# Adjacency counts stored as integer bytes under the FP8 view, with the aggregation scales adjusted for both layers

A Trainium2 kernel in raw Bass, reviewed for correctness before it was run.

## The reference

~~~python
import numpy as np
import jax
import jax.numpy as jnp
def _softmax(x, axis=-1):
    return jax.nn.softmax(x, axis=axis)
def _gelu(x):
    return jax.nn.gelu(x, approximate=True)
def _silu(x):
    return jax.nn.silu(x)
def _sigmoid(x):
    return jax.nn.sigmoid(x)
def _layernorm(x, axis=-1, eps=1e-05):
    m = jnp.mean(x, axis=axis, keepdims=True)
    v = jnp.var(x, axis=axis, keepdims=True)
    return (x - m) / jnp.sqrt(v + eps)
def _scatter_add(tgt, idx, src, axis=0):
    return tgt.at[idx].add(src)
def _segment_sum(src, seg, n):
    return jax.ops.segment_sum(src, seg, n)
kernel_name = 'mk_gnn_preln_d1_gnn_r8_5a9f36'
def setup_inputs(seed: int=0):
    np.random.seed(seed)
    _w = jnp.asarray
    def _rec_inputs():
        import jax
        import jax.numpy as jnp
        _gk = jax.random.key(seed)
        x = -0.000202 + 1 * jax.random.normal(jax.random.fold_in(_gk, 1), (6250, 64), jnp.float32)
        src = jax.random.randint(jax.random.fold_in(_gk, 2), (200000,), 0, 6250, jnp.int32)
        dst = jax.random.randint(jax.random.fold_in(_gk, 3), (200000,), 0, 6250, jnp.int32)
        _o = jnp.argsort(dst, stable=True)
        src = src[_o]
        dst = dst[_o]
        return (x, src, dst)
    x, src, dst = _rec_inputs()
    def _L0_gnn_setup():
        import jax, jax.numpy as jnp
        import numpy as np
        N_NODES = 12500
        N_EDGES = 200000
        D = 64
        def _ngcf_conv(x, W1, W2, src, dst, n_nodes):
            ones = jnp.ones(src.shape[0], dtype=x.dtype)
            deg_out = jnp.clip(jax.ops.segment_sum(ones, src, num_segments=n_nodes), 1.0)
            deg_in = jnp.clip(jax.ops.segment_sum(ones, dst, num_segments=n_nodes), 1.0)
            norm = jax.lax.rsqrt(deg_out[src] * deg_in[dst])
            h_src = x[src]
            h_dst = x[dst]
            msg = (h_src @ W1 + h_src * h_dst @ W2) * norm[:, None]
            agg = jax.ops.segment_sum(msg, dst, num_segments=n_nodes)
            return x @ W1 + agg
        key = jax.random.key(seed)
        ks = jax.random.split(key, 8)
        s = 1.0 / np.sqrt(D)
        return {'x': jax.random.normal(ks[0], (N_NODES, D), dtype=jnp.float32), 'edge_src': jax.random.randint(ks[1], (N_EDGES,), 0, N_NODES, dtype=jnp.int32), 'edge_dst': jax.random.randint(ks[2], (N_EDGES,), 0, N_NODES, dtype=jnp.int32), 'W1_1': jax.random.normal(ks[3], (D, D), dtype=jnp.float32) * s, 'W2_1': jax.random.normal(ks[4], (D, D), dtype=jnp.float32) * s, 'W1_2': jax.random.normal(ks[5], (D, D), dtype=jnp.float32) * s, 'W2_2': jax.random.normal(ks[6], (D, D), dtype=jnp.float32) * s}
    _L0_gnn_all = _L0_gnn_setup()
    _L0_gnn_in = {k: v for k, v in _L0_gnn_all.items() if k in ('W1_1', 'W2_1', 'W1_2', 'W2_2')}
    del _L0_gnn_all
    return {'x': x, 'src': src, 'dst': dst, 'L0_gnn_W1_1': _L0_gnn_in['W1_1'], 'L0_gnn_W2_1': _L0_gnn_in['W2_1'], 'L0_gnn_W1_2': _L0_gnn_in['W1_2'], 'L0_gnn_W2_2': _L0_gnn_in['W2_2']}
def reference(x, src, dst, L0_gnn_W1_1, L0_gnn_W2_1, L0_gnn_W1_2, L0_gnn_W2_2):
    import jax
    import jax.numpy as jnp
    def _L0_gnn_ref(x, edge_src, edge_dst, W1_1, W2_1, W1_2, W2_2):
        import jax, jax.numpy as jnp
        import numpy as np
        N_NODES = 12500
        N_EDGES = 200000
        D = 64
        def _ngcf_conv(x, W1, W2, src, dst, n_nodes):
            ones = jnp.ones(src.shape[0], dtype=x.dtype)
            deg_out = jnp.clip(jax.ops.segment_sum(ones, src, num_segments=n_nodes), 1.0)
            deg_in = jnp.clip(jax.ops.segment_sum(ones, dst, num_segments=n_nodes), 1.0)
            norm = jax.lax.rsqrt(deg_out[src] * deg_in[dst])
            h_src = x[src]
            h_dst = x[dst]
            msg = (h_src @ W1 + h_src * h_dst @ W2) * norm[:, None]
            agg = jax.ops.segment_sum(msg, dst, num_segments=n_nodes)
            return x @ W1 + agg
        n = x.shape[0]
        h = _ngcf_conv(x, W1_1, W2_1, edge_src, edge_dst, n)
        h = jax.nn.relu(h)
        h = _ngcf_conv(h, W1_2, W2_2, edge_src, edge_dst, n)
        return h
    h = jnp.maximum(_layernorm(x, axis=-1), 0.0)
    x = x + _L0_gnn_ref(h, src, dst, L0_gnn_W1_1, L0_gnn_W2_1, L0_gnn_W1_2, L0_gnn_W2_2)
    return x
_drawn_inputs = setup_inputs
def setup_inputs(seed=0):
    import zlib
    import numpy as np
    out = dict(_drawn_inputs(seed))
    spreads = {}
    factors = {}
    for name, (base, spread) in spreads.items():
        noise = np.random.default_rng([zlib.crc32(name.encode()), seed]).standard_normal(out[name].shape)
        drawn = base * np.exp(spread * noise) if base else spread * noise
        out[name] = jnp.asarray(drawn.astype(out[name].dtype))
    for name, factor in factors.items():
        out[name] = (out[name] * factor).astype(out[name].dtype)
    return out
~~~

## The kernel before

This version passed the check below.

Parts that the change does not touch are left out, as marked.

~~~python
from contextlib import ExitStack
import numpy as np
import concourse.bass as bass
from concourse import mybir
ACT = mybir.ActivationFunctionType
ALU = mybir.AluOpType
AX = mybir.AxisListType
BF16 = mybir.dt.bfloat16
FP16 = mybir.dt.float16
FP8 = mybir.dt.float8e4
F32 = mybir.dt.float32
I16 = mybir.dt.int16
I32 = mybir.dt.int32
N, E, F = 6250, 200000, 64
T = 49
NP = T * 128
HU, HUNITS = 48, 33
HC = HU * HUNITS
HK = 8
HL, HH = 64, 2 * T
H0_AT = HUNITS - 3
SB = 4
HB = (HUNITS + 1) // 2
HW = HU * HL + HK * (HH + 1)
HR = 2 * (HU + HK)
HPC = 3
D = 3
CH = T + 1
WC = D * CH
W = 2088
GW = 168
GD = GW * D
NG = 13
WG = 17
WP = WG * 128
SLOTS, XS = 128, 144
CHUNKS, SUP = 1600, 40
EP = CHUNKS * 128 + 256
FAR = 1 << 20
KEY0 = 256
KM = 8192
PROJECT_AT = (2, 3, 5)
S2E = 10
UW = 28
NB = 3
G1S = 4096.0
RES = NG - 1 - NB
EPS = 1e-05
def group_windows(g):
    return min(GW, W - g * GW)
def tiles_done(g):
    return T if g == NG - 1 else GD * (g + 1) // 128
def host_arrays(x, src, dst, w11, w21, w12, w22):
    x = np.asarray(x)
    src, dst = np.asarray(src), np.asarray(dst)
    sd = np.zeros((EP, 2), np.int32)
    sd[:, 0], sd[:, 1] = np.arange(EP) % 128, FAR
    sd[:E, 0], sd[:E, 1] = src, dst
    dl = np.full((CHUNKS, 128), FAR, np.int32)
    dl.reshape(-1)[:E] = dst
    sh = np.full((128, HC), 1 << 14, np.int32)
    sh.reshape(-1)[:E] = src
    t = np.full((2 * HB, HU, 128), 1 << 14, np.int32)
    t[:HUNITS] = sh.T.reshape(HUNITS, HU, 128)
    st = np.zeros((HB, 128, 128), np.int32)
    st[:, :2 * HU] = t.reshape(HB, 2 * HU, 128)
    st[:, 2 * HU:HR] = t[:, HU - HK:].reshape(HB, 2 * HK, 128)
    st[:, HR] = HL
    st = np.ascontiguousarray(st.transpose(1, 0, 2)).reshape(128, HB * 128)
    xr = np.zeros((NP, F), x.dtype)
    xr[:N] = x
    xt = np.zeros((F, NP), x.dtype)
    xt[:, :N] = x.T
    a, b = np.asarray(w11), np.asarray(w21)
    ws = [np.concatenate([a, a], 0), np.concatenate([b, b], 0)]
    ws += [np.concatenate([np.asarray(a), np.asarray(b)], 0) for a, b in ((w11, w21), (w12, w22))]
    return {
        "sd": sd, "dl": dl, "lastc": np.ascontiguousarray(dl[:, 127].reshape(SUP, SUP)),
        "lasts": np.ascontiguousarray(dl[SUP - 1::SUP, 127].reshape(1, SUP)), "srch": sh, "srct": st,
        "xr": np.ascontiguousarray(xr.reshape(T, 128, F).transpose(1, 0, 2)).reshape(128, T * F),
        "xt": xt, "w": np.ascontiguousarray(np.concatenate(ws, 1)),
        "cst": constants(), "gr": positions(),
    }
C_ID, C_DM, C_Q = 0, 128, 320
C_X = C_Q + WG
C_G = C_X + 1
C_END = C_G + NG
def constants():
    c = np.zeros((128, C_END), np.float32)
    c[:, C_ID:C_ID + 128] = np.eye(128)
    for m in range(HL):
        c[m, C_DM + HL + m] += 0.5
        c[(m - 1) % HL, C_DM + HL + m] += -0.5 if m else 0.5
    c[:, C_Q:C_Q + WG] = D * (128 * np.arange(WG)[None, :] + np.arange(128)[:, None])
    c[:, C_X] = SLOTS + np.arange(128) % (XS - SLOTS)
    c[:, C_G:C_G + NG] = GD * np.arange(NG)
    return c
def positions():
    x = np.concatenate([np.tile(np.arange(HL) + 0.5, HU), np.tile(np.arange(HH + 1) - 0.5, HK)])
    x = x.astype(np.float32).view(np.uint32) >> 16
    return (x[0::2] | x[1::2] << 16).astype(np.uint32).view(np.int32).reshape(1, HW // 2)
class Count:
    def __init__(self, sem):
        self.sem, self.n = sem, 0
    def up(self, instruction):
        instruction.then_inc(self.sem, 1)
        self.n += 1
        return self.n
SEQ = list(range(RES, NG - 1)) + list(range(RES)) + [NG - 1]
ORDER = [(1, g) for g in range(NG)] + [(2, g) for g in SEQ]
AT = {x: i for i, x in enumerate(ORDER)}
KNOWN = tiles_done(NG - 4)
EVICTIONS = W // 6
HALVES = ((0, 25), (25, T))
PARTS = ((0, 9), (9, WG))
PC = HC // HPC
LB = 3
SEGMENTS = [(t, min(t + 8, KNOWN)) for t in range(0, KNOWN, 8)]
# ... lines 119 to 133 left out
def windows_until(n):
    return UW * min(n, 6 * (NG - 1)) + 24 * max(0, n - 6 * (NG - 1))
def evictions_until(g):
    return min(28 * (g + 1), EVICTIONS)
# ... lines 138 to 144 left out
def build(nc, sd, dl, lastc, lasts, srch, srct, xr, xt, w, cst, gr, out):
    ctx = ExitStack()
    def sb(name, shape, dt):
        return ctx.enter_context(nc.sbuf_tensor(name, shape, dt))
    def sem(name):
        return ctx.enter_context(nc.semaphore(name))
    def scratch(name, shape, dt):
        return nc.dram_tensor(name, shape, dt, kind="Internal").ap()
# ... lines 153 to 159 left out
    C = sb("C", [128, C_END], F32)
# ... lines 161 to 164 left out
    AB = sb("AB", [128, NB * CH * GD], FP8)
    AL = sb("AL", [128, CH * D * group_windows(NG - 1)], FP8)
    lo_t = sb("lo_t", [128, WP], BF16)
    key_t = sb("key_t", [128, WP], BF16)
    oh_lo = sb("oh_lo", [128, 2, UW * 128], BF16)
    oh_hi = sb("oh_hi", [128, 2, UW * WC], BF16)
    hT = sb("hT", [128, NP], F32)
    rows = sb("rows", [128, T, F], F32)
    gq = sb("gq", [128, T, 2 * F], FP16)
    oh_hi_flat = oh_hi[:, :, :].rearrange("p b x -> p (b x)")
    oh_lo_flat = oh_lo[:, :, :].rearrange("p b x -> p (b x)")
    gqs = {1: gq[:, :, :],
           2: oh_hi_flat[:, 0:T * 2 * F].bitcast(FP16).rearrange("p (t f) -> p t f", f=2 * F)}
    ep = sb("ep", [128, 5, 2, GD], F32)
    dinv, Tt, Vt, Yt, xo = (ep[:, j] for j in range(5))
    sm = sb("sm", [128, 1024], F32)
    i1 = sb("i1", [128, 3, WG], I32)
# ... lines 182 to 210 left out
    PS = ctx.enter_context(nc.psum_tensor("PS", [128, 8 * 512], F32))
    def bank(b, n=1):
        return PS[:, 512 * b:512 * (b + n)]
    at = [0]
    def lay(n, dt, size):
        v = AB[:, at[0]:at[0] + n * size].bitcast(dt)
        at[0] += n * size
        assert at[0] <= NB * CH * GD
# ... lines 219 to 225 left out
    key_q = lay(WP, BF16, 2)
    hi_h = lay(HC, BF16, 2)
    oh_s = lay(SB * HW, FP8, 1).rearrange("p (b x) -> p b x", b=SB)
    lot = lay(HB * 128, BF16, 2)
    keys = AL[0:1, 0:4 * WP].bitcast(F32)
    s_i = hT[:, 0:HC].bitcast(I32)
    lot_i = hT[:, HC:HC + HB * 128].bitcast(I32)
    s_16, lot_16 = (hT[:, a:a + n // 2].bitcast(I16) for a, n in ((4000, HC), (5000, HB * 128)))
    grid = ep[:, :, :, :].rearrange("p a b d -> p (a b d)").bitcast(BF16)[:, 0:2 * HW]
    dst_i = oh_lo[:, 0, 0:2 * (HC + 1)].bitcast(I32)
    not_sorted = oh_lo[:, 1, 0:HC]
    idf = C[:, C_ID:C_ID + 128]
    q3 = C[:, C_Q:C_Q + WG]
# ... lines 239 to 242 left out
    xsq = gq[:, :, :].rearrange("p t f -> p (t f)").bitcast(F32).rearrange("p (t f) -> p t f", f=F)
    rf, ri = row[:, :], row[:, :].bitcast(I32)
    r2w = r2.rearrange("p (w n) -> p w n", n=SUP)
    r3w = r3.rearrange("p (w n) -> p w n", n=128)
# ... lines 247 to 271 left out
    v_key, v_top, v_w8, v_e8, v_off = (sem(f"v_{x}") for x in ("key", "top", "w8", "e8", "off"))
    v_degi, v_dinv, v_counts, v_dego, v_dro = (sem(f"v_{x}") for x in ("degi", "dinv", "counts", "dego", "dro"))
    v_rows, v_gq, v_xoh, v_t, v_u, v_o = (sem(f"v_{x}") for x in ("rows", "gq", "xoh", "t", "u", "o"))
    v_gm, v_two, v_sc, v_chk, v_bad, v_flag = (sem(f"v_{x}") for x in ("gm", "two", "sc", "chk", "bad", "flag"))
    a_oh, a_sq, a_root, a_tr, a_a, a_gq = (sem(f"a_{x}") for x in ("oh", "sq", "root", "tr", "a", "gq"))
    a_y, a_e, a_g = (sem(f"a_{x}") for x in ("y", "e", "g"))
# ... lines 278 to 280 left out
    NORM, TABLES, TRANSPOSES = 2, 6, 6 + 13
# ... lines 282 to 300 left out
    def a_buf(g):
        if g == NG - 1:
            return AL[:, :]
        return AB[:, (g % NB) * CH * GD:(g % NB + 1) * CH * GD]
    def a_rows(g):
        return a_buf(g).rearrange("p (s d) -> p s d", s=CH)
    def unit_lo(g, k):
        n = unit_windows(g)
        return oh_lo[:, (HUNITS + 6 * g + k) % 2, 0:n * 128].rearrange("p (w s c) -> p w s c", s=128, c=2)
    def unit_hi(g, k, n=None):
        n = n or unit_windows(g)
        return oh_hi[:, (HUNITS + 6 * g + k) % 2, 0:n * WC].rearrange("p (w s c) -> p w s c", s=WC, c=2)
    def acc(layer, g):
        return bank(4 + AT[layer, g] % 2)
    def sync(e):
# ... lines 316 to 323 left out
        def load_group(layer, g):
# ... lines 325 to 330 left out
            elif i >= NG + 2:
                e.wait_ge(v_u, NG + 3 * (i - 1 - NG))
            e.dma_start(dinv[0:m, b, 0:n], dinv_dram[:, g * GD:g * GD + n].to_broadcast([m, n])).then_inc(s_dinv[b], 16)
            if layer == 2:
                k = i - NG
# ... lines 336 to 396 left out
        e.wait_ge(p_a, W)
        e.dma_start(dst_i, bass.AP(tensor=dl.tensor, offset=0, ap=[[HC, 128], [1, HC + 1]])).then_inc(s_dst, 16)
        keep_features(2, tiles_done(NG - 2), T, s_gt[1])
        load_group(2, SEQ[0])
# ... lines 401 to 440 left out
    def vector(e):
# ... lines 442 to 481 left out
        def search(k, part):
# ... lines 483 to 496 left out
            elif k == 1:
                e.wait_ge(v_own, own.up(e.scalar_tensor_tensor(chunk[:, w_], below[0][:, w_], float(SUP), below[1][:, w_],
                                                               ALU.mult, ALU.add)))
                e.tensor_copy(i1[:, 1, w_], chunk[:, w_]).then_inc(v_idx[1], 1)
# ... lines 501 to 507 left out
        def norm_subtract(k):
            t0, t1 = HALVES[k]
            e.tensor_tensor(xc[:, t0:t1, :], xc[:, t0:t1, :], per_node(mean[:, t0:t1], t1 - t0), ALU.subtract).then_inc(v_sub, 1)
        def norm_variance(k):
            t0, t1 = HALVES[k]
            e.wait_ge(a_sq, k + 1)
            return own.up(e.tensor_reduce(var[:, t0:t1], xsq[:, t0:t1, :], AX.X, ALU.add))
        def norm_scale(k):
            t0, t1 = HALVES[k]
            e.scalar_tensor_tensor(xc[:, t0:t1, :], xc[:, t0:t1, :], 0.0, per_node(r_n[:, t0:t1], t1 - t0),
                                   ALU.max, ALU.mult).then_inc(v_norm, 1)
        def table_count(k):
            e.wait_ge(v_own, own.up(e.tensor_scalar(flag, relw, k + 1.0, None, ALU.is_lt)))
# ... lines 521 to 537 left out
        for u in range(HUNITS):
# ... lines 539 to 567 left out
            elif u == 14:
                e.wait_ge(g_row[2][0], 16 * 9)
                e.wait_ge(g_row[2][1], 16 * 8)
                e.wait_ge(v_own, own.up(e.tensor_tensor(relw, gs[:, :, :, 1], per_window(q3, XS), ALU.subtract)))
            elif u == 15:
                e.wait_ge(v_own, own.up(e.tensor_scalar(u_w, gs_16, 127, None, ALU.bitwise_and)))
                e.wait_ge(v_own, summed)
                e.tensor_scalar(var, var, 1.0 / F, EPS, ALU.mult, ALU.add).then_inc(v_var, 1)
            elif u == 16:
                e.wait_ge(v_own, own.up(e.tensor_copy(lo_q, u_16)))
                e.wait_ge(v_own, own.up(e.tensor_scalar(flag, relw, float(D), -float(KEY0), ALU.is_lt, ALU.mult)))
            elif u == 17:
                e.wait_ge(v_own, own.up(e.tensor_tensor(key_w, flag[:, :, 0:128], relw[:, :, 0:128], ALU.add)))
            elif u == 18:
                e.wait_ge(v_own, add_up(le[:, 2 * WG:3 * WG], flag, XS))
                e.wait_ge(v_own, own.up(e.tensor_scalar(le[:, 2 * WG:3 * WG], le[:, 2 * WG:3 * WG], -1.0 / KEY0, None, ALU.mult)))
                own.up(e.tensor_reduce(bad[:, 1:2], le[:, 2 * WG:3 * WG], AX.X, ALU.max))
                e.scalar_tensor_tensor(key, le[:, 2 * WG:3 * WG], float(KM), q3, ALU.mult, ALU.add).then_inc(v_key, 1)
            elif u == 19:
                e.wait_ge(v_own, own.up(e.tensor_scalar(u_w, gs_16, 5, -4, ALU.logical_shift_right, ALU.bitwise_and)))
            elif u == 20:
                e.tensor_tensor(key_w, key_w, u_w, ALU.add).then_inc(v_tab, 1)
            elif u == 21:
                e.wait_ge(s_key[2], 16)
                e.max(top[0:1, :], keys).then_inc(v_top, 1)
            elif u == 23:
                e.wait_ge(v_var, 1)
# ... lines 595 to 611 left out
            elif u == 31:
                e.wait_ge(g_x8[1], 16)
                e.wait_ge(v_own, own.up(e.tensor_tensor(rel8, sd8[:, 1:2], q8, ALU.subtract)))
                e.wait_ge(v_own, own.up(e.tensor_scalar(late, rel8, float(D), float(FAR), ALU.is_ge, ALU.mult)))
                e.wait_ge(v_own, own.up(e.tensor_tensor(dst8, sd8[:, 1:2], late, ALU.add)))
                e.tensor_tensor(off8, dst8.to_broadcast([128, NG]), C[:, C_G:C_G + NG], ALU.subtract).then_inc(v_off, 1)
            elif u == 32:
                d3 = deg_i.rearrange("p (w j) -> p w j", j=D)
                l3 = le.rearrange("p (j w) -> p j w", w=WG)
                own.up(e.tensor_copy(d3[:, :, 0], l3[:, 0, :]))
                for j in range(1, D):
                    made = own.up(e.tensor_tensor(d3[:, :, j], l3[:, j, :], l3[:, j - 1, :], ALU.subtract))
                e.wait_ge(v_own, made)
                e.tensor_scalar(deg_i, deg_i, 1.0, None, ALU.max).then_inc(v_degi, 1)
                e.wait_ge(v_degi, 1)
            hist_one_hots(u)
# ... lines 628 to 633 left out
                                pairs(lo_t[:, w0:w0 + n], n, 128), ALU.is_equal).then_inc(v_oh, 1)
            def high():
                e.tensor_tensor(hi[:, :, 0:D * T, :], ik2.unsqueeze(1).to_broadcast([128, n // 2, D * T, 2]),
                                pairs(key_t[:, w0:w0 + n], n, D * T), ALU.is_equal).then_inc(v_oh, 1)
            def ones():
                e.memset(unit_hi(g, k, UW)[:, :, D * T:, :], 1.0).then_inc(v_oh, 1)
            if u == 0:
                e.wait_ge(a_tr, TABLES)
                e.wait_ge(g_cst, 3)
                e.wait_ge(p_hu, HUNITS - 2)
                ones()
                high()
                e.wait_ge(p_hu, HUNITS - 1)
                low()
            elif u == 1:
                low()
                e.wait_ge(p_hu, HUNITS)
                ones()
                high()
            else:
                e.wait_ge(p_a, windows_until(u - 1))
                low()
                high()
        def degrees_out_counts():
            e.wait_ge(p_hu, HUNITS)
            e.wait_ge(v_own, own.up(e.tensor_copy(signs[0:HL], bank(5)[0:HL, 0:HH + 1])))
            e.wait_ge(v_own, own.up(e.tensor_tensor(counts[0:HL], signs[0:HL, 1:HH + 1], signs[0:HL, 0:HH], ALU.subtract)))
            e.scalar_tensor_tensor(counts[0:HL], counts[0:HL], 0.5, bank(4)[0:HL, 0:HH], ALU.mult, ALU.add).then_inc(v_counts, 1)
        def degrees_out():
            e.wait_ge(p_hist, 1)
            e.wait_ge(v_own, own.up(e.tensor_copy(deg_o, bank(6)[:, 0:T])))
            e.tensor_scalar(deg_o, deg_o, 1.0, None, ALU.max).then_inc(v_dego, 1)
            e.wait_ge(v_dego, 1)
            rsqrt(r_o, deg_o, T, 3, v_dro)
        def low_half(layer, t0, t1, scale, halves):
            e.wait_ge(a_gq, halves)
            e.scalar_tensor_tensor(gqs[layer][:, t0:t1, F:2 * F], rows[:, t0:t1, :], scale, gqs[layer][:, t0:t1, 0:F],
                                   ALU.mult, ALU.subtract).then_inc(v_gq, 1)
        def first_features(k):
            if k < 4:
                t0, t1 = quarter(k)
                if k == 0:
                    e.wait_ge(p_tr, TRANSPOSES)
                e.tensor_tensor(rows[:, t0:t1, :], rows[:, t0:t1, :], per_node(r_o[:, t0:t1], t1 - t0),
                                ALU.mult).then_inc(v_rows, 1)
            if k:
                low_half(1, *quarter(k - 1), G1S, k)
        def extra_one_hot(layer, g):
            i = AT[layer, g]
            n = group_windows(g) * D
            if i == 0:
                e.wait_ge(v_off, 1)
                e.wait_ge(g_cst, 4)
            if i >= 2:
                e.wait_ge(p_l, i - 1)
            e.tensor_scalar(xoh[:, i % 2, 0:n], io[:, 0:n], off8[:, g:g + 1], None, ALU.is_equal).then_inc(v_xoh, 1)
        def scale_first(g):
            n, b = group_windows(g) * D, g % 2
            e.wait_ge(p_l, g + 1)
            e.wait_ge(s_dinv[b], 16 * (g // 2 + 1))
            if g >= 2:
                e.wait_ge(p_e, g - 1)
            e.scalar_tensor_tensor(Tt[:, b, 0:n], acc(1, g)[:, 0:n], 1.0 / G1S, dinv[:, b, 0:n], ALU.mult,
                                   ALU.mult).then_inc(v_t, 1)
        def product(g):
            n, b = group_windows(g) * D, g % 2
            if g == 0:
                e.wait_ge(s_twice, 16)
            e.wait_ge(v_t, g + 1)
            e.tensor_tensor(Vt[:, b, 0:n], Tt[:, b, 0:n], hT[:, g * GD:g * GD + n], ALU.mult).then_inc(v_u, 1)
        def largest_row():
            e.memset(row[:, 4:132], 1.0).then_inc(v_two, 1)
            e.wait_ge(a_g, tiles_done(NG - 4))
            e.tensor_reduce(gm, row_sums[:, 0:KNOWN], AX.X, ALU.max).then_inc(v_gm, 1)
        def second_scale():
            unit_ = float(1 << 23)
            e.wait_ge(p_sc, 1)
            e.wait_ge(v_own, own.up(e.tensor_reduce(rf[:, 0:1], bank(6)[0:1, 0:128], AX.X, ALU.max)))
            e.wait_ge(v_own, own.up(e.tensor_scalar(ri[:, 1:2], ri[:, 0:1], 0x7F800000, None, ALU.bitwise_and)))
            e.wait_ge(v_own, own.up(e.tensor_scalar(ri[:, 1:2], ri[:, 1:2], 20 * unit_, None, ALU.max)))
            e.tensor_scalar(ri[:, 2:3], ri[:, 1:2], -1.0, (254 + S2E) * unit_, ALU.mult, ALU.add).then_inc(v_two, 1)
            e.tensor_scalar(ri[:, 3:4], ri[:, 1:2], S2E * unit_, None, ALU.subtract).then_inc(v_two, 1)
        def second_scale_columns():
            e.wait_ge(p_sc, 2)
            e.tensor_copy(s2, bank(6)[:, 128:129]).then_inc(v_sc, 1)
            e.tensor_copy(inv, bank(6)[:, 129:130]).then_inc(v_sc, 1)
        for g in range(NG):
            for v in range(group_windows(g) // 6):
                for k in units_at(g, v):
                    one_hots(g, k)
                    if g == 0 and k == 1:
                        degrees_out_counts()
                        rsqrt(r_i, deg_i, D * WG, 2, v_dinv)
                    if g == 0 and k == 2:
                        degrees_out()
                    if g == 0 and k >= 3:
                        first_features(k - 3)
                    if g == 1 and k <= 1:
                        first_features(k + 3)
                    if g >= 2 and k == 1:
                        scale_first(g - 2)
                    if g >= 2 and k == (2 if g < NG - 1 else 1):
                        product(g - 2)
                if g and v == 0:
                    extra_one_hot(1, g - 1)
                if g == NG - 1 and v == 8:
                    largest_row()
                if g == NG - 1 and v == 9:
                    second_scale()
                if g == NG - 1 and v == 11:
                    second_scale_columns()
        scale_first(NG - 2)
        product(NG - 2)
        extra_one_hot(1, NG - 1)
        e.wait_ge(v_sc, 2)
        e.wait_ge(p_a, W)
        halves = 4
        def second_low_half(i):
            low_half(2, *SEGMENTS[i], s2, 4 + i + 1)
        e.wait_ge(a_g, tiles_done(NG - 4))
        for i in range(5):
            second_low_half(i)
        e.wait_ge(a_g, tiles_done(NG - 3))
        second_low_half(5)
        scale_first(NG - 1)
        product(NG - 1)
        e.wait_ge(a_g, tiles_done(NG - 2))
        second_low_half(6)
        def check_entries(g):
            i = SEQ.index(g)
            n = group_windows(g) * D
            if g < RES:
                e.wait_ge(s_ar[g % NB], 16 * (g // NB + 1))
            else:
                e.wait_ge(a_a, evictions_until(g))
            if i:
                e.wait_ge(v_chk, i)
            e.tensor_scalar(oh_lo[:, 1, HC:HC + n], a_rows(g)[:, T, :], 1.0, None, ALU.mult, ALU.max,
                            accum_out=checks[:, g:g + 1]).then_inc(v_chk, 1)
        def sorted_check():
            e.wait_ge(s_dst, 16)
            own.up(e.scalar_tensor_tensor(not_sorted, dst_i[:, 0:HC], 1.0, dst_i[:, 1:HC + 1], ALU.mult, ALU.is_gt,
                                          accum_out=bad[:, 0:1]))
        def scale_second(g):
            i = AT[2, g]
            n, b, k = group_windows(g) * D, i % 2, i - NG
            h, P_, T_, U_ = hT[:, g * GD:g * GD + n], acc(2, g)[:, 0:n], Tt[:, b, 0:n], Vt[:, b, 0:n]
            e.wait_ge(a_y, k + 1)
            e.wait_ge(p_l, i + 1)
            e.wait_ge(s_dinv[b], 16 * (i // 2 + 1))
            e.wait_ge(p_e, i - 1)
            e.scalar_tensor_tensor(T_[0:F], P_[0:F], inv[0:F], Yt[0:F, b, 0:n], ALU.mult, ALU.add).then_inc(v_t, 1)
            e.wait_ge(v_t, i + 1)
            e.tensor_tensor(T_[0:F], T_[0:F], dinv[0:F, b, 0:n], ALU.mult).then_inc(v_u, 1)
            e.wait_ge(v_u, NG + 3 * k + 1)
            if k == 0:
                e.wait_ge(a_e, NG)
            e.tensor_tensor(U_[0:F], T_[0:F], h[0:F], ALU.add).then_inc(v_u, 1)
            e.tensor_tensor(U_[F:128], T_[0:F], h[0:F], ALU.mult).then_inc(v_u, 1)
        def add_input(g):
            i = AT[2, g]
            b, k, mo = i % 2, i - NG, out_n(g)
            e.wait_ge(p_e, i + 1)
            e.wait_ge(s_xt[b], 16 * (k // 2 + 1))
            e.tensor_tensor(xo[0:F, b, 0:mo], bank(6)[0:F, 0:mo], xo[0:F, b, 0:mo], ALU.add).then_inc(v_o, 1)
        def flag_parts():
            e.wait_ge(v_chk, NG)
            own.up(e.tensor_reduce(worst, checks, AX.X, ALU.max))
            e.wait_ge(a_g, T)
            e.wait_ge(v_own, own.up(e.tensor_reduce(gm, row_sums, AX.X, ALU.max)))
            own.up(e.tensor_scalar(bad[:, 2:3], gm, s2, 60000.0, ALU.mult, ALU.is_ge))
            own.up(e.tensor_scalar(bad[:, 1:2], bad[:, 1:2], XS - 0.5, None, ALU.is_ge))
            e.wait_ge(v_own, own.up(e.tensor_scalar(total[0:1, 0:1], top[0:1, 7:8], (SLOTS + 1.0) * KM, None, ALU.is_ge)))
            e.wait_ge(v_own, own.up(e.scalar_tensor_tensor(bad[:, 0:1], worst, 15.5, bad[:, 0:1], ALU.is_ge, ALU.add)))
            e.wait_ge(v_own, own.up(e.tensor_tensor(bad[:, 0:1], bad[:, 0:1], bad[:, 1:2], ALU.add)))
            e.wait_ge(v_own, own.up(e.tensor_tensor(bad[:, 0:1], bad[:, 0:1], bad[:, 2:3], ALU.add)))
            e.memset(bad[:, 2:3], 1.0).then_inc(v_bad, 1)
        def flag_out():
            e.wait_ge(p_flag, 1)
            e.wait_ge(v_own, own.up(e.tensor_tensor(total[0:1, 0:1], total[0:1, 0:1], bank(7)[0:1, 0:1], ALU.add)))
            e.tensor_scalar(flag_i[:, :], total[0:1, 0:1], 0.5, None, ALU.is_ge).then_inc(v_flag, 1)
        check_entries(SEQ[0])
        extra_one_hot(2, SEQ[0])
        e.wait_ge(a_g, T)
        second_low_half(7)
        for i in range(1, NG):
            g = SEQ[i]
            check_entries(g)
            if i == 2:
                sorted_check()
            if i == NG - 1:
                flag_parts()
            extra_one_hot(2, g)
            if i == 1:
                scale_second(SEQ[0])
            if i == NG - 1:
                flag_out()
            add_input(SEQ[i - 1])
            scale_second(g)
        add_input(SEQ[-1])
    def scalar(e):
        def differences(u, m):
            i = 4 * u + m
            c0, n = hist_grid(u, m)
            e.wait_ge(p_d, i + 1)
            if u >= SB and m == 0:
                e.wait_ge(p_hu, u - SB + 1)
            e.activation(oh_s[:, u % SB, c0:c0 + 2 * n].rearrange("p (h x) -> p h x", h=2),
                         bank(2 * (i % 2), 2).rearrange("p (h x) -> p h x", h=2)[:, :, 0:n], ACT.Sign,
                         saturate=False).then_inc(a_oh, 1)
        def square(k):
            t0, t1 = HALVES[k]
            e.wait_ge(v_sub, k + 1)
            e.activation(xsq[:, t0:t1, :], xc[:, t0:t1, :], ACT.Square).then_inc(a_sq, 1)
        def square_root(v, n):
            e.activation(tmp[:, 0:n], v, ACT.Sqrt).then_inc(a_root, 1)
        def table_copy(job):
            o, w0 = ((lo_t, key_t)[job // 3], 8 * (job % 3))
            n = min(8, WG - w0)
            e.wait_ge(p_tr, job + 1)
            e.activation(o[:, w0 * 128:(w0 + n) * 128], bank(6 + job % 2).bitcast(BF16)[:, 0:n * 128],
                         ACT.Copy).then_inc(a_tr, 1)
        def h0_copy(job):
            t0 = 4 * job
            n = min(4, T - t0)
            if job == 0:
                e.wait_ge(v_h, 2 * HPC)
            e.wait_ge(p_tr, TABLES + job + 1)
            e.activation(hT[0:F, t0 * 128:(t0 + n) * 128], bank(6 + job % 2)[0:F, 0:n * 128], ACT.Copy).then_inc(a_tr, 1)
        for u in range(SB - 1):
            for m in range(4):
                differences(u, m)
        for u in range(HUNITS):
            if u == 6:
                square(0)
            if u == 8:
                square(1)
            if u == 15:
                e.wait_ge(v_var, 1)
                square_root(var, T)
            for m in range(4):
                if u + SB - 1 < HUNITS:
                    differences(u + SB - 1, m)
                if 20 <= u < 23 and m % 2:
                    table_copy(2 * (u - 20) + m // 2)
                if u >= H0_AT:
                    h0_copy(4 * (u - H0_AT) + m)
        h0_copy(12)
        def evict(g, v):
            i = 28 * g + v
            e.wait_ge(p_a, 6 * (i + 1))
            if v == 0 and NB <= g < NG - 1:
                e.wait_ge(p_l, g - NB + 1)
                e.wait_ge(s_aw, 16 * (g - NB + 1))
            e.activation(a_rows(g)[:, :, 18 * v:18 * v + 18].rearrange("p s (b w) -> p b s w", b=2),
                         bank(2 * (i % 2), 2).rearrange("p (b x) -> p b x", b=2)[:, :, 0:3 * WC]
                         .rearrange("p b (s w) -> p b s w", s=CH), ACT.Copy, saturate=True).then_inc(a_a, 1)
        def high_half(layer, t0, t1, scale):
            e.activation(gqs[layer][:, t0:t1, 0:F], rows[:, t0:t1, :], ACT.Copy, scale=scale).then_inc(a_gq, 1)
        def scale_rows(g):
            t0, t1 = row_tiles(g)
            e.wait_ge(p_g, g + 1)
            if g == 0:
                e.wait_ge(v_gq, 4)
            for t in range(t0, t1):
                e.activation(rows[:, t, :], bank(7)[:, (t - t0) * F:(t - t0 + 1) * F], ACT.Copy, scale=r_o[:, t:t + 1],
                             accum_out=row_sums[:, t:t + 1]).then_inc(a_g, 1)
        def relu(g):
            n = group_windows(g) * D
            e.wait_ge(p_e, g + 1)
            if g == 0:
                e.wait_ge(s_twice, 16)
            e.activation(hT[0:F, g * GD:g * GD + n], bank(6)[0:F, 0:n], ACT.Relu).then_inc(a_e, 1)
        for g in range(NG):
            evs = group_windows(g) // 6
            for v in range(evs):
                for k in units_at(g, v):
                    if g == 0 and k == 0:
                        e.wait_ge(v_degi, 1)
                        square_root(deg_i, D * WG)
                    if g == 0 and k == 2:
                        e.wait_ge(v_dego, 1)
                        e.wait_ge(v_dinv, 1)
                        square_root(deg_o, T)
                    if g == 0 and k >= 3 or g == 1 and k == 0:
                        q = k - 3 + 6 * g
                        e.wait_ge(v_rows, q + 1)
                        high_half(1, *quarter(q), G1S)
                evict(g, v)
                if g >= 3 and v == 3:
                    scale_rows(g - 3)
                if g >= 2 and v == evs * PROJECT_AT[2] // 8:
                    relu(g - 2)
        scale_rows(NG - 3)
        e.wait_ge(v_sc, 2)
        e.wait_ge(p_a, W)
        e.wait_ge(a_g, tiles_done(NG - 4))
        for i in range(5):
            high_half(2, *SEGMENTS[i], s2)
        e.wait_ge(a_g, tiles_done(NG - 3))
        high_half(2, *SEGMENTS[5], s2)
        relu(NG - 2)
        scale_rows(NG - 2)
        e.wait_ge(a_g, tiles_done(NG - 2))
        high_half(2, *SEGMENTS[6], s2)
        relu(NG - 1)
        scale_rows(NG - 1)
        e.wait_ge(a_g, T)
        high_half(2, *SEGMENTS[7], s2)
        def second_part(g):
            i = AT[2, g]
            n, b = group_windows(g) * D, i % 2
            e.wait_ge(p_l, i + 1)
            if i >= NG + 2:
                e.wait_ge(v_t, i - 1)
            e.activation(Yt[0:F, b, 0:n], acc(2, g)[F:128, 0:n], ACT.Copy, scale=inv[F:128]).then_inc(a_y, 1)
        for g in SEQ:
            second_part(g)
    def tensor(e):
# ... lines 953 to 1039 left out
        def aggregate(layer, g, a, b):
# ... lines 1041 to 1049 left out
            for s in range(a, b):
                piece = features_at(layer, s)
                if i in (0, NG) and (s == 0 or features_at(layer, s - 1) != piece):
                    e.wait_ge(v_gq, piece + (4 if layer == 2 else 0))
                e.matmul(acc(layer, g)[:, 0:n], lhsT=gqs[layer][:, s, :], rhs=a_rows(g)[:, s, :], start=s == 0, stop=False)
        def aggregate_extra(layer, g):
            i = AT[layer, g]
# ... lines 1057 to 1059 left out
            e.wait_ge(v_xoh, i + 1)
            e.matmul(acc(layer, g)[:, 0:n], lhsT=xg[:, layer - 1, :], rhs=xoh[:, i % 2, 0:n],
                     start=False, stop=True).then_inc(p_l, 1)
        def project_first(g, part):
# ... lines 1064 to 1074 left out
            elif part == 1:
                e.wait_ge(v_t, g + 1)
                e.matmul(o, lhsT=wt[:, 0:F], rhs=Tt[:, b, 0:n], start=False, stop=False)
            else:
                e.wait_ge(v_u, g + 1)
# ... lines 1080 to 1102 left out
        def scale_columns():
            e.wait_ge(v_two, 3)
            e.matmul(bank(6)[:, 128:130], lhsT=rf[:, 4:132], rhs=rf[:, 2:4], start=True, stop=True).then_inc(p_sc, 1)
        for g in range(NG):
# ... lines 1107 to 1161 left out
    FB = F + 1
    PT = 7
# ... lines 1164 to 1167 left out
    agg3 = agg.rearrange("p (t f) -> p t f", f=FB)
    dlo, dhi = lay(HC, F32, 4), lay(HC, F32, 4)
    sidx, didx = lay(HC, I32, 4), lay(HC, I32, 4)
    msg = lay(FB, F32, 4)
    soh, shi = lay(128, F32, 4), lay(T, F32, 4)
# ... lines 1173 to 1178 left out
    NF = PT * FB
# ... lines 1180 to 1184 left out
    def slow_sync(e):
        e.dma_start(rows_flat, xr).then_inc(s_x, 16)
        e.dma_start(sidx, srch).then_inc(s_edge, 16)
        e.dma_start(didx, bass.AP(tensor=dl.tensor, offset=0, ap=[[HC, 128], [1, HC]])).then_inc(s_edge, 16)
        for layer in (1, 2):
            e.wait_ge(z_v, layer)
# ... lines 1191 to 1196 left out
    def slow_gpsimd(e):
        for layer in (1, 2):
            e.wait_ge(s_feat, 16 * layer)
            with e.Fori(0, HC) as c:
                take(e, t_vg)
                e.indirect_dma_start(msg[:, 0:F], None, slow_dram,
# ... lines 1203 to 1211 left out
    def slow_tensor(e):
# ... lines 1213 to 1216 left out
        for layer in (1, 2):
            e.wait_ge(z_near, layer)
            sums(True, False).then_inc(t_pv, 1)
            with e.Fori(0, HC) as c:
                take(e, t_vp, 2)
                sums(False, False).then_inc(t_pv, 1)
# ... lines 1223 to 1233 left out
    def slow_vector(e):
# ... lines 1235 to 1248 left out
        for t0, t1 in HALVES:
            e.tensor_tensor(xc[:, t0:t1, :], xc[:, t0:t1, :], per_node(mean[:, t0:t1], t1 - t0), ALU.subtract).then_inc(z_sub, 1)
        e.wait_ge(z_sq, 2)
        then(e.tensor_reduce(var, xsq, AX.X, ALU.add))
        e.tensor_scalar(var, var, 1.0 / F, EPS, ALU.mult, ALU.add).then_inc(z_var, 1)
        e.wait_ge(z_var, 1)
        rsqrt(r_n, var, 1)
        then(e.scalar_tensor_tensor(xc, xc, 0.0, per_node(r_n), ALU.max, ALU.mult))
        e.wait_ge(s_edge, 32)
        then(e.tensor_scalar(sidx, sidx, NP - 1.0, None, ALU.min))
# ... lines 1259 to 1262 left out
        for layer in (1, 2):
# ... lines 1264 to 1269 left out
            take(e, t_pv)
            with e.Fori(0, HC) as c:
                e.tensor_copy(cidx, sidx[:, bass.ds(c, 1)]).then_inc(t_vg, 1)
                e.tensor_scalar(soh, il2[:, :, 0], dlo[:, bass.ds(c, 1)], None, ALU.is_equal).then_inc(t_vp, 1)
# ... lines 1274 to 1284 left out
            if layer == 1:
                e.tensor_scalar(deg_i[:, 0:T], agg3[:, :, F], 1.0, None, ALU.max).then_inc(z_deg, 1)
                e.wait_ge(z_deg, 1)
                rsqrt(r_i[:, 0:T], deg_i[:, 0:T], 2)
# ... lines 1289 to 1294 left out
            with e.Fori(0, T) as t:
# ... lines 1296 to 1299 left out
                if layer == 1:
                    to = rows[:, bass.ds(t, 1), :].rearrange("p a f -> p (a f)")
                    e.tensor_scalar(to, layer_out(1), 0.0, None, ALU.max).then_inc(t_vp, 1)
                else:
                    to = xout[:, bass.ds(t * 128, 128)]
# ... lines 1305 to 1332 left out
def kernel(x, src, dst, L0_gnn_W1_1, L0_gnn_W2_1, L0_gnn_W1_2, L0_gnn_W2_2):
# ... lines 1334 to 1338 left out
    args = [nc.dram_tensor(k, v.shape, mybir.dt.from_np(v.dtype), kind="ExternalInput").ap() for k, v in arrays.items()]
    args.append(nc.dram_tensor("out_0_dram", (F, N), F32, kind="ExternalOutput").ap())
# ... lines 1341 to 1344 left out
~~~

## The change

The edge-count matrix is evicted from PSUM as unsigned bytes instead of as FP8 numbers, while the matmuls go on reading the same bytes as FP8. For the small counts that the kernel allows, the byte n read as FP8 e4m3 is n times 2^-9, so the matrix is linear in the count with a unit of 2^-9. The lost factor of 512 is given back where the accumulators are scaled: `A_ONE / G1S` in layer 1 and an exponent raised by `A_LOG` in `inv` for layer 2. The check on the largest entry reads the counts back as integers.

~~~diff
--- before.py
+++ after.py
@@ -8,8 +8,9 @@
 BF16 = mybir.dt.bfloat16
 FP16 = mybir.dt.float16
 FP8 = mybir.dt.float8e4
 F32 = mybir.dt.float32
+U8 = mybir.dt.uint8
 I16 = mybir.dt.int16
 I32 = mybir.dt.int32
 N, E, F = 6250, 200000, 64
 T = 49
@@ -43,8 +44,10 @@
 S2E = 10
 UW = 28
 NB = 3
 G1S = 4096.0
+A_LOG = 9
+A_ONE = float(1 << A_LOG)
 RES = NG - 1 - NB
 EPS = 1e-05
 def group_windows(g):
     return min(GW, W - g * GW)
@@ -692,9 +695,9 @@
             e.wait_ge(p_l, g + 1)
             e.wait_ge(s_dinv[b], 16 * (g // 2 + 1))
             if g >= 2:
                 e.wait_ge(p_e, g - 1)
-            e.scalar_tensor_tensor(Tt[:, b, 0:n], acc(1, g)[:, 0:n], 1.0 / G1S, dinv[:, b, 0:n], ALU.mult,
+            e.scalar_tensor_tensor(Tt[:, b, 0:n], acc(1, g)[:, 0:n], A_ONE / G1S, dinv[:, b, 0:n], ALU.mult,
                                    ALU.mult).then_inc(v_t, 1)
         def product(g):
             n, b = group_windows(g) * D, g % 2
             if g == 0:
@@ -711,9 +714,9 @@
             e.wait_ge(v_own, own.up(e.tensor_reduce(rf[:, 0:1], bank(6)[0:1, 0:128], AX.X, ALU.max)))
             e.wait_ge(v_own, own.up(e.tensor_scalar(ri[:, 1:2], ri[:, 0:1], 0x7F800000, None, ALU.bitwise_and)))
             e.wait_ge(v_own, own.up(e.tensor_scalar(ri[:, 1:2], ri[:, 1:2], 20 * unit_, None, ALU.max)))
             e.tensor_scalar(ri[:, 2:3], ri[:, 1:2], -1.0, (254 + S2E) * unit_, ALU.mult, ALU.add).then_inc(v_two, 1)
-            e.tensor_scalar(ri[:, 3:4], ri[:, 1:2], S2E * unit_, None, ALU.subtract).then_inc(v_two, 1)
+            e.tensor_scalar(ri[:, 3:4], ri[:, 1:2], (S2E - A_LOG) * unit_, None, ALU.subtract).then_inc(v_two, 1)
         def second_scale_columns():
             e.wait_ge(p_sc, 2)
             e.tensor_copy(s2, bank(6)[:, 128:129]).then_inc(v_sc, 1)
             e.tensor_copy(inv, bank(6)[:, 129:130]).then_inc(v_sc, 1)
@@ -767,9 +770,9 @@
             else:
                 e.wait_ge(a_a, evictions_until(g))
             if i:
                 e.wait_ge(v_chk, i)
-            e.tensor_scalar(oh_lo[:, 1, HC:HC + n], a_rows(g)[:, T, :], 1.0, None, ALU.mult, ALU.max,
+            e.tensor_scalar(oh_lo[:, 1, HC:HC + n], a_rows(g)[:, T, :].bitcast(U8), 1.0, None, ALU.mult, ALU.max,
                             accum_out=checks[:, g:g + 1]).then_inc(v_chk, 1)
         def sorted_check():
             e.wait_ge(s_dst, 16)
             own.up(e.scalar_tensor_tensor(not_sorted, dst_i[:, 0:HC], 1.0, dst_i[:, 1:HC + 1], ALU.mult, ALU.is_gt,
@@ -884,9 +887,9 @@
             e.wait_ge(p_a, 6 * (i + 1))
             if v == 0 and NB <= g < NG - 1:
                 e.wait_ge(p_l, g - NB + 1)
                 e.wait_ge(s_aw, 16 * (g - NB + 1))
-            e.activation(a_rows(g)[:, :, 18 * v:18 * v + 18].rearrange("p s (b w) -> p b s w", b=2),
+            e.activation(a_rows(g)[:, :, 18 * v:18 * v + 18].bitcast(U8).rearrange("p s (b w) -> p b s w", b=2),
                          bank(2 * (i % 2), 2).rearrange("p (b x) -> p b x", b=2)[:, :, 0:3 * WC]
                          .rearrange("p b (s w) -> p b s w", s=CH), ACT.Copy, saturate=True).then_inc(a_a, 1)
         def high_half(layer, t0, t1, scale):
             e.activation(gqs[layer][:, t0:t1, 0:F], rows[:, t0:t1, :], ACT.Copy, scale=scale).then_inc(a_gq, 1)
~~~

## The check

The check is the build for the chip, then a run in the instruction-level simulator with its race detector on. The run must end, and the outputs must be finite and agree with the reference within bounds. The ways it can end:

A. it passes
B. a data race: two accesses to the same memory (SBUF, PSUM or DRAM) that nothing orders, a PSUM bank conflict among them
C. a semaphore race: a wait that different increments can meet, or an increment or clear that is not ordered with a wait and can change what the wait sees
D. deadlock or hang: instructions wait on each other for ever, whether the build finds the cycle, the simulator stops, or the run times out
E. NaN or inf turns up in an output or on the way
F. wrong values: finite, but they differ from the reference by more than the check allows
G. a read of memory that was never written or still holds another tile's data, or an access out of bounds
H. the build refuses the kernel: no space, an operand or instruction that the hardware rules do not allow, or a check of the builder such as low-precision accumulation
I. the chip stops the program with an error

## The review, before the run

**Encoding.** In e4m3 with bias 7, bytes 0 to 7 are subnormals n·2^-9. Bytes 8 to 15 are 2^-6·(1+m/8) = (8+m)·2^-9, and byte 16 is 2^-5 = 16·2^-9. The map is linear over every count that `worst, 15.5` lets through. The ones row cannot exceed 128, below the uint8 limit of 255, and `for s in range(a, b)` runs over feature tiles, for which row T has none. A matmul that flushed FP8 subnormals would break this, but nothing shown says it does.

**Scale back, layer 1.** `scale_first` multiplies the whole accumulator by `A_ONE / G1S` = 512/4096. This is right for terms that came through A.

**Scale back, layer 2.** With biased exponent e, `ri[:, 2:3]` gives s2 = 2^(137-e). `ri[:, 3:4]` is now (e-1)<<23, so inv = 2^(e-128) and s2·inv = 2^9. All values are multiples of 2^23 and exact in fp32. `second_part` and `scale_second` both use `inv`, so hi and lo halves agree.

**The other contributor to the accumulator (least trusted).** `acc(layer, g)` is a sum of two kinds of matmul. `aggregate` uses `rhs=a_rows(g)[:, s, :]`, now in units of 2^-9. `aggregate_extra` adds `lhsT=xg[:, layer - 1, :], rhs=xoh[:, i % 2, 0:n]` into the same group with `start=False, stop=True`.

`xoh` comes from `tensor_scalar(xoh..., io..., off8[:, g:g + 1], None, ALU.is_equal)`, which writes 1.0. The diff touches neither `xoh` nor `xg`. In the earlier version one edge weighed 1.0 on both paths, so `xg` must carry the scale of `gqs`. Now an edge in A weighs 2^-9, an extra edge weighs 1.0, and the common factor 512 is applied to both. Every extra edge counts 512 times, in both layers.

**Are there extra edges?** A window holds D = 3 destinations with a mean of 200000·3/6250 = 96 edges, and `SLOTS` is 128. For Poisson(96), P(X ≥ 129) is about 7.7e-4. Over some 2084 windows that gives about 1.6 overflowing windows, so the chance of none is about 0.2. The top-8 search and the 16 extra slots per window suggest the data does overflow.

**Size of the error.** The norm is about 1/32, so one extra edge adds about 512/32 = 16 messages' worth to a node whose right value is near 1. Layer 2 applies the factor again and multiplies by an inflated `h_dst`. It also spreads the inflated row to its neighbours. Affected rows would be off by tens to hundreds.

**Would the fallback hide it?** `gm·s2 >= 60000` needs a row about 29 to 58 times the largest row of the first 39 tiles. A blown row inside those tiles lowers s2 instead, and one outside them is typically about ten times too large. The other flags (143.5 edges, eighth window at 129, entry 15.5, `sorted_check`) do not see this. An fp16 infinity needs a similarly extreme ratio.

**Ordering.** No wait or increment changes. `evict` still waits `p_a`, then `p_l` and `s_aw` before reuse, and increments `a_a`. `check_entries` still waits `s_ar` or `a_a`. Byte ranges are identical, so there is no new race or deadlock.

**Dtypes and build.** The bitcasts are between 1-byte types on views of unchanged shape, in SBUF, so the 4-byte PSUM write rule is not involved. PSUM holds exact integers, so conversion to uint8 is exact. `saturate=True` with an integer output is a small build doubt. The VectorE check converts uint8 to fp32 and keeps `checks` in counts, matching 15.5.

**Uninitialised reads.** The same bytes are written and read as before.

Chances: A 10%, B 1%, C 1%, D 1%, E 3%, F 78%, G 1%, H 4%, I 1%.

Forecast: F

## The result

The version gave wrong values.

~~~text
output 0 (6250, 64): relative error 1.146e+01 (under 2e-2 is asked for); farthest at (5345, 55): 4643.0546875 for 1.03744375705719
~~~

## The repair

A later version passed the same check. Against the failing version:

~~~diff
--- before.py
+++ after.py
@@ -683,19 +683,19 @@
                 low_half(1, *quarter(k - 1), G1S, k)
         def extra_one_hot(layer, g):
             i = AT[layer, g]
             n = group_windows(g) * D
             if i == 0:
                 e.wait_ge(v_off, 1)
                 e.wait_ge(g_cst, 4)
             if i >= 2:
                 e.wait_ge(p_l, i - 1)
-            e.tensor_scalar(xoh[:, i % 2, 0:n], io[:, 0:n], off8[:, g:g + 1], None, ALU.is_equal).then_inc(v_xoh, 1)
+            e.tensor_scalar(xoh[:, i % 2, 0:n], io[:, 0:n], off8[:, g:g + 1], 1.0 / A_ONE, ALU.is_equal, ALU.mult).then_inc(v_xoh, 1)
         def scale_first(g):
             n, b = group_windows(g) * D, g % 2
             e.wait_ge(p_l, g + 1)
             e.wait_ge(s_dinv[b], 16 * (g // 2 + 1))
             if g >= 2:
                 e.wait_ge(p_e, g - 1)
             e.scalar_tensor_tensor(Tt[:, b, 0:n], acc(1, g)[:, 0:n], A_ONE / G1S, dinv[:, b, 0:n], ALU.mult,
                                    ALU.mult).then_inc(v_t, 1)
         def product(g):
~~~

## Why

The fault is a change of unit applied to one of the two matmul sources that add into one accumulator.

The change makes `evict` store the edge count n as a byte through `.bitcast(U8)`. `aggregate` still reads that byte as FP8, so n edges weigh n·2^-9. The scaling lines give the factor back. Layer 1 multiplies the accumulator by `A_ONE / G1S`, which is 512/4096. Layer 2 raises `inv` through `(S2E - A_LOG) * unit_`. With biased exponent e, s2 is 2^(137-e) and `inv` is 2^(e-128), so their product is 2^9.

The accumulator `acc(layer, g)` is not filled by `aggregate` alone. `aggregate_extra` closes the same group with `lhsT=xg[:, layer - 1, :], rhs=xoh[:, i % 2, 0:n]` and `start=False, stop=True`. Its one-hot came from `off8[:, g:g + 1], None, ALU.is_equal`, whose result is 1.0 or 0. The change left that line alone.

In layer 1, with features scaled by `G1S`, the outcome is:

- before the change: (Σ count·f + Σ f_extra), both in units of one edge;
- in the failing version: 512·(2^-9·Σ count·f + Σ f_extra) = Σ count·f + 512·Σ f_extra.

Each edge that travels through the extra slots is counted 512 times. The scale-back is needed by the first term and inflates the second. Layer 2 has the same form through s2·inv = 2^9. It also starts from features that layer 1 has already inflated, and its second product multiplies by `h`. Edges also carry an inflated row to other nodes. A finite value of 4643.0546875 where 1.03744375705719 is due is what such a chain can produce. No NaN or inf was reported; what the check reports is the relative error 1.146e+01 against 2e-2.

The repair is one line. It replaces `None, ALU.is_equal` by `1.0 / A_ONE, ALU.is_equal, ALU.mult`, so the one-hot holds 2^-9 instead of 1.0. Both matmuls then add in units of 2^-9 edges, and the unchanged factors of 512 restore both. This is a cure, since it corrects the weight of the edges themselves and leaves the check and its bounds alone.

The repair also tells what was not at fault. The bitcast in `evict`, the bitcast in `check_entries`, `A_ONE / G1S` and the new exponent of `inv` all stand in the passing version. The simulator therefore reads the small FP8 bytes as the linear scale that the change relies on. And because the repair alters only nonzero entries of `xoh`, the tested data must have at least one edge on the extra path.

Several things are not settled. How many windows overflow, and by how many edges, is not printed. Node 5345 may be the destination of an extra edge or a node reached from one. The split of its 4643 between the layers was not run. The lines that fill `xg` and that act on the flag are left out, and no value of a flag is printed, so it is not shown how near any fallback test came to firing.

## On a chip

Provided that the chip reads the small FP8 bytes as the simulator does, which nothing shown settles, wrong sums of the same kind should appear on a chip with no error raised, since the fault is arithmetic in the code: both matmuls accumulate into one PSUM group, and one of them is 512 times too heavy after scaling. This rests on the code; no run on a chip is shown.

## The review in hindsight

The forecast and the named cause were both right. The deciding step was to list every matmul that feeds `acc(layer, g)`, not only the one whose operand had changed. The review then noted that "The diff touches neither `xoh` nor `xg`" while the common factor 512 is applied to both.

The step that turned this from a possible fault into a likely failure was the estimate for the data: a mean of 96 edges per window against `SLOTS` of 128, giving about 1.6 overflowing windows. That estimate was a probability, and it left about 0.2 for no overflow. The repair shows that the path was in use.

One figure was too low. "Affected rows would be off by tens to hundreds" did not follow the compounding through layer 2 with numbers, and the farthest value was off by about 4642. The doubts about `saturate=True` with an integer output and about flushed FP8 subnormals came to nothing in the build and the simulator, as the passing version keeps the integer output and the FP8 reading of small bytes; the chip's handling of FP8 subnormals stays open.

## What to carry to other kernels

When a change gives one matmul operand a new unit and repays it after accumulation, list every matmul that adds into that PSUM group and check that each carries the same unit. Pay most attention to side paths for overflow or leftover items, which may build their operand elsewhere with an implied 1.0, as `ALU.is_equal` does here, that the diff does not show. Work out from the input sizes whether the test data reaches the side path: here a mean of 96 against 128 slots made it likely, and the failing run together with the repair confirmed it.
